# A change to a kernel

A Trainium2 kernel in raw Bass. Each change is traced through the code before it is run; then its result is given, and at the end why.

## The inputs

The reference program's inputs, by name, type and shape:

~~~text
x: float32 [64, 64, 512]
cond_2048: float32 [64, 512]
L0_cond_W_emb: float32 [512, 1024]
L0_cond_b_emb: float32 [1024]
L0_cond_g_norm: float32 [512]
L0_cond_W_qkv: float32 [512, 1536]
L0_cond_g_q: float32 [32]
L0_cond_g_k: float32 [32]
L0_cond_W_out: float32 [512, 512]
L2_cond_W_ih: float32 [512, 1536]
L2_cond_W_hh: float32 [512, 1536]
L2_cond_b_ih: float32 [1536]
L2_cond_b_hh: float32 [1536]
L3_cond_coupling: float32 [512, 512]
L3_cond_bias: float32 [512]
~~~

## The kernel

This version passes the check below. Parts that the changes do not touch are left out, as marked.

~~~python
from contextlib import ExitStack
import concourse.bass as bass
from concourse import mybir
ALU = mybir.AluOpType
ACT = mybir.ActivationFunctionType
AX = mybir.AxisListType
F32 = mybir.dt.float32
F16 = mybir.dt.float16
I32 = mybir.dt.int32
WS = 64.0
PART = 128
EPS = 1e-6
# ... lines 13 to 15 left out
HEADS = 16
# ... lines 17 to 35 left out
        self.before = half - 1 if u == 0 else half
    def later(self, d, count):
        n = self.n + d
        return None if isinstance(n, int) and n >= count else n
def need(eng, sem, value):
# ... lines 41 to 47 stand in the diff
    DH = D // HEADS
    NPAIR = B // 2
    TOK = 2 * T
    assert TOK == PART and KC == 4 and B == 64 and T == 64
    with ExitStack() as ctx:
        def sb(name, shape, dt=F32, stack=ctx):
            return stack.enter_context(nc.sbuf_tensor(name, shape, dt))
        def sem(name, stack=ctx):
            return stack.enter_context(nc.semaphore(name))
        XR = sb("XR", [PART, KC, B, T])
        condT = sb("condT", [PART, KC, B])
        ident = sb("ident", [PART, PART])
        Wx = sb("Wx", [PART, 2, KC, G3], F16)
        later = dict(
            Wih=Wx, Whh=sb("Whh", [PART, 2, KC, G3], F16), Cp=sb("Cp", [PART, 2, KC, D], F16),
            seedRZ=sb("seedRZ", [PART, 2, KC, B]), seedN=sb("seedN", [PART, 2, KC, B]),
            biasF=sb("biasF", [PART, KC, B]), alphas=sb("alphas", [PART, 1]), pshift=sb("pshift", [PART, 1]))
        banks = dict(
            psA=ctx.enter_context(nc.psum_tensor("psA", [PART, 2, D], F32)), psB=ctx.enter_context(nc.psum_tensor("psB", [PART, 2, D], F32)),
            psQ=ctx.enter_context(nc.psum_tensor("psQ", [PART, 3, D], F32)), psO=ctx.enter_context(nc.psum_tensor("psO", [PART, KC, PART], F32)))
        names = ("wih_in marked seeded_rz seeded_n xs_hi xs_ready gi_done rz_done gn_done sig_done an_done bn_done nn_done d_done zd_done h_done "
                 "hs_hi hs_ready X3_done X3b_done V_done W_done Z_done PA_done Q4_done E1_done E2_done T_done B3_done E3_done S_step P_step "
                 "th_done ts_hi ts_ready sq_done w_done r_done f_done q_done qp_done Q_done P_done ob_done")
        S = {n: sem("s_" + n) for n in names.split()}
        x2_done, x2_first = sem("x2_done"), sem("x2_first")
        ts_ = sb("ts", [PART, 2, KC, B], F16)
        first4 = sb("first4", [PART, 4, KC, B])
# ... lines 75 to 85 stand in the diff
    DH = D // HEADS
    NP = B // 2
    N0, N1, N2, N3 = (Pair(NP - d, (NP - d) // 2, (NP - d) % 2) for d in (1, 2, 3, 4))
    FIRST2 = [Pair(n, 0, n) for n in range(2)]
# ... lines 90 to 93 left out
    def sb(name, shape, dt=F32):
        return ctx.enter_context(nc.sbuf_tensor(name, shape, dt))
    def sem(name):
        return sems.enter_context(nc.semaphore(name))
# ... lines 98 to 100 left out
    WT = sb("WT", [PART, KC, 2, B])
    lidx, gqk = sb("lidx", [PART, 1]), sb("gqk", [PART, 1])
    Vt = [sb(f"Vt{u}", [PART, 2, D], F16) for u in range(2)]
    vT, brz = sb("vT", [PART, 10 * KC + 2]), sb("brz", [PART, 2 * KC])
# ... lines 105 to 107 left out
    halves = front[:, 2:4, :].rearrange("p v n -> p (v n)").bitcast(F16).rearrange("p (h i s k) -> p h i s k", h=2, i=2, k=T)
    xa = front[:, 4, :].rearrange("p (c b t) -> p c b t", c=KC, b=2)
    sq = front[:, 5:7, :]
    xn = [front[:, 7 + u, :].bitcast(F16).rearrange("p (i c n) -> p i c n", i=2, c=KC) for u in range(2)]
# ... lines 112 to 122 stand in the diff
    PT = sb("PT", [PART, 2, 2, KC, PART], F16)
    oT = sb("oT", [PART, 2, KC, PART], F16)
    x1 = sb("x1", [PART, 2, 2, KC, 2, T], F16)
    rows = [sb(f"rows{u}", [PART, KC, D], F16) for u in range(2)]
    um = [sb(f"um{u}", [PART, KC, 2, T]) for u in range(2)]
    room = [sb(f"room{u}", [PART, KC * D])[:, :] for u in range(2)]
    E = [room[u][:, 0:KC * D // 2].bitcast(F16).rearrange("p (c n) -> p c n", c=KC) for u in range(2)]
    wo32, cp32 = (r.rearrange("p (c n) -> p c n", c=KC) for r in room)
    stage, split32 = ([room[v][:, (2 + k) * D:(3 + k) * D] for k in range(2)] for v in range(2))
    split = [a.bitcast(F16).rearrange("p (i n) -> p i n", i=2) for a in split32]
    x1_last = [a.rearrange("p v n -> p (v n)").bitcast(F16).rearrange("p (v i c b t) -> p v i c b t", v=2, i=2, c=KC, b=2)
# ... lines 134 to 138 left out
    condtok, igt = (front[0:B, 2 + u, :] for u in range(2))
# ... lines 140 to 143 left out
    psA, psB, psQ, psO = (banks[n] for n in ("psA", "psB", "psQ", "psO"))
    psL = [psQ[:, b, :].rearrange("p (c v t) -> p c v t", v=2, c=KC) for b in range(2)]
    psW = psQ[:, 2, 0:KC * B].rearrange("p (c b) -> p c b", c=KC)
    Elast = [room[u][:, KC * D // 2:].bitcast(F16).rearrange("p (c n) -> p c n", c=KC) for u in range(2)]
    psF0, th0 = (psA[:, n, 0:KC * B].rearrange("p (c b) -> p c b", c=KC) for n in range(2))
    psE = psQ[:, 0, :].rearrange("p (m b) -> p m b", m=2 * KC)
# ... lines 150 to 153 left out
    def last_use(eng, p):
        if p.n == N2.n:
            eng.wait_ge(rs_T, NP)
# ... lines 157 to 163 stand in the diff
        return p.n + 1 if p.n < 2 else p.n - NP + 5
    def of_b(p, b):
# ... lines 166 to 172 stand in the diff
    w1_T, emb_done = sem("w1_T"), sem("emb_done")
    wq_hi, wq_ready, w_scaled = (sem(n) for n in ("wq_hi", "wq_ready", "w_scaled"))
    wv_hi, wv_ready, mod_ready, gain_step = (sem(n) for n in ("wv_hi", "wv_ready", "mod_ready", "gain_step"))
    x_in = [sem(f"x_in{u}") for u in range(2)]
    xr_in = [sem(f"xr_in{u}") for u in range(4)]
    rows_in = [sem(f"rows_in{u}") for u in range(2)]
    um_first, us_first = sem("um_first"), sem("us_first")
    last_blank, x1_moved, last_moved = sem("last_blank"), sem("x1_moved"), sem("last_moved")
    ssx_done, ms_done, lm_done, guess_done, rs_step = (
        sem(n) for n in ("ssx_done", "ms_done", "lm_done", "guess_done", "rs_step"))
    rs_T, xr_done, xa_done, xb_done = sem("rs_T"), sem("xr_done"), sem("xa_done"), sem("xb_done")
    xn_hi, xn_ready = sem("xn_hi"), sem("xn_ready")
# ... lines 185 to 190 stand in the diff
    mix0_done, mix_done, o_hi, o_ready = sem("mix0_done"), sem("mix_done"), sem("o_hi"), sem("o_ready")
    proj_done, x1_done, x1_hi, x1_ready = sem("proj_done"), sem("x1_done"), sem("x1_hi"), sem("x1_ready")
    e_built, samp_done, um_done, us_done = (sem(n) for n in ("e_built", "samp_done", "um_done", "us_done"))
    cp_in, wo_in, wo_plus, wo_hi, wo_lo, cp_hi, cp_lo, wr_hi, wr_lo = (
        sem(n) for n in ("cp_in", "wo_in", "wo_plus", "wo_hi", "wo_lo", "cp_hi", "cp_lo", "wr_hi", "wr_lo"))
    wr_in = [sem(f"wr_in{k}") for k in range(2)]
    ph_done, pl_done, pt_in, exp_half = sem("ph_done"), sem("pl_done"), sem("pt_in"), sem("exp_half")
    wih_out = [sem(f"wih_out{u}") for u in range(2)]
    def wq_piece(k, i):
        return Wqkv[:, i, k % KC, k // KC * D:(k // KC + 1) * D]
# ... lines 201 to 210 left out
    def wr_free(eng, k):
        if k >= 3 * KC + 2:
            eng.wait_ge(wih_out[k % 2], (k - 3 * KC) // 2 * 16)
    def pairs_at(i):
        def pair(d):
            n = i + d
            return Pair(n, n // 2, n % 2) if 0 <= n < NP else None
# ... lines 218 to 222 left out
    def _(sp):
        def load_x(p):
            need(sp, rs_T, p.n - 1)
            sp.dma_start(xtok[p.u][:, :], x[bass.ds(p.n * 2, 2), :, :].rearrange("b t d -> (b t) d")).then_inc(x_in[p.u], 16)
            sp.dma_start(of_pair(p).rearrange("p c b t -> p c (b t)"), x_turned[p.n, :, :, :]).then_inc(xr_in[p.n % 4], 16)
        def load_rows(p, b):
            need(sp, e_built, p.n * 2 + b - 1)
            sp.dma_start(rows[b][:, :, :].rearrange("p c n -> p (c n)"), rows_dram[bass.ds(p.n * 2 + b, 1), :, :]
                         .rearrange("a c n -> (a c n)").partition_broadcast(PART)).then_inc(rows_in[b], 16)
        def move_x1(p):
            x1 = x1_of(p)
            if p.n == 0:
                sp.wait_ge(last_blank, 1)
            if p.n >= N2.n:
                sp.wait_ge(last_blank, p.n - N2.n + 2)
            sp.wait_ge(x1_ready, p.n + 1)
# ... lines 239 to 243 left out
            sp.dma_start(x1[PART - 1:PART, 1, :, 0:KC - 1, :, :].rearrange("p i c b t -> p i (c b t)"),
                         x1[0:1, 0, :, 1:KC, :, :].rearrange("p i c b t -> p i (c b t)")).then_inc(moved, 16)
        def load_wr(k):
            if k < 2:
                sp.wait_ge(cp_lo, KC)
                sp.wait_ge(wo_lo, KC)
            need(sp, wr_lo, k - 1)
            sp.dma_start(stage[k % 2], wr_source(k)).then_inc(wr_in[k % 2], 16)
        def turn_p(p, h):
            sp.wait_ge(pl_done, p.n * 2 + h + 1)
# ... lines 254 to 259 stand in the diff
            sp.dma_start(wih_dram[n // 3 * PART:(n // 3 + 1) * PART, :, n % 3 * D:(n % 3 + 1) * D], split[k % 2][:, :, :])\
                .then_inc(wih_out[k % 2], 16)
        def load_wih(g):
            sp.wait_ge(qkv_done, (NP - 1) * 3 + g + 1)
            if g == 0:
                for u in range(2):
                    sp.wait_ge(wih_out[u], 3 * KC // 2 * 16)
            for i in range(2):
                sp.dma_start(Wih[:, i, :, g * D:(g + 1) * D],
                             wih_dram[:, i, g * D:(g + 1) * D].rearrange("(c p) n -> p c n", p=PART)).then_inc(S_["wih_in"], 16)
        def slot(pair, i):
# ... lines 271 to 275 left out
            if i == 2:
                sp.wait_ge(rows_ready, 1)
                sp.dma_start(rows_dram.rearrange("b c n -> b (c n)"), i0h.rearrange("b c n -> b (c n)")).then_inc(rows_out, 16)
                sp.wait_ge(rows_out, 16)
            if i == NP - 1:
# ... lines 281 to 285 left out
            if i == NP - 1:
                load_wih(1)
                load_wih(2)
            if 0 <= i + 1 - WR_FROM < WR_PIECES:
# ... lines 290 to 295 stand in the diff
        for c in range(KC):
            sp.dma_start(we32[c], W_emb[c * PART:(c + 1) * PART, :]).then_inc(wemb_in[c], 16)
# ... lines 298 to 304 stand in the diff
        load_x(THIRD)
        sp.wait_ge(emb_done, 1)
        sp.dma_start(cp32, coupling_turned.rearrange("(c p) n -> p c n", p=PART)).then_inc(cp_in, 16)
        sp.dma_start(wo32, W_out.rearrange("(c p) n -> p c n", p=PART)).then_inc(wo_in, 16)
        run(sp, slot)
# ... lines 310 to 317 left out
    def _(pool):
        nc.gpsimd.memset(ident[:, :], 0.0).then_inc(consts, 1)
# ... lines 320 to 332 left out
        def low_wv(k):
            pool.wait_ge(wv_hi, k - 2 * KC + 1)
            nc.gpsimd.tensor_tensor(wq_piece(k, 1), wq32_piece(k), wq_piece(k, 0), ALU.subtract).then_inc(wv_ready, 1)
        def add_one_to_wo():
            pool.wait_ge(wo_in, 16)
            for c in range(KC):
                d = wo32[:, c, c * PART:(c + 1) * PART]
                nc.gpsimd.tensor_tensor(d, d, ident[:, :], ALU.add).then_inc(wo_plus, 1)
        def low_wo(c):
            pool.wait_ge(wo_hi, c + 1)
            nc.gpsimd.tensor_tensor(Wo[:, 1, c, :], wo32[:, c, :], Wo[:, 0, c, :], ALU.subtract).then_inc(wo_lo, 1)
# ... lines 344 to 363 left out
        def low_halves(p):
            for h in range(2):
                pool.wait_ge(ph_done, p.n * 2 + h + 1)
                nc.gpsimd.tensor_tensor(halves[:, h, 1, :, :], S[:, 8 * h:8 * h + 8, :], halves[:, h, 0, :, :], ALU.subtract).then_inc(pl_done, 1)
        def low_x1(p):
# ... lines 369 to 372 left out
            nc.gpsimd.tensor_tensor(x1[:, 0, 1, :, :, :].rearrange("p c b t -> p c (b t)"), of_pair(p).rearrange("p c b t -> p c (b t)"),
                                    x1[:, 0, 0, :, :, :].rearrange("p c b t -> p c (b t)"), ALU.subtract).then_inc(x1_ready, 1)
# ... lines 375 to 381 left out
        def low_x(p):
            pool.wait_ge(xn_hi, p.n + 1)
            nc.gpsimd.tensor_tensor(xn[p.u][:, 1, :, :], xa[:, :, :, :].rearrange("p c b t -> p c (b t)"), xn[p.u][:, 0, :, :],
                                    ALU.subtract).then_inc(xn_ready, 1)
# ... lines 386 to 415 left out
        nc.gpsimd.tensor_tensor(hs0[:, 1, :, :], condT[:, :, :], hs0[:, 0, :, :], ALU.subtract).then_inc(S_["hs_ready"], 1)
# ... lines 417 to 428 left out
        nc.gpsimd.tensor_tensor(xs0[:, 1, :], XR[:, :, :, 0].rearrange("p c b -> p (c b)"), xs0[:, 0, :], ALU.subtract)\
            .then_inc(S_["xs_ready"], 1)
        pool.wait_ge(S_["xs_hi"], 2)
        nc.gpsimd.tensor_tensor(xs1[:, 1, :], XR[:, :, :, 1].rearrange("p c b -> p (c b)"), xs1[:, 0, :], ALU.subtract)\
            .then_inc(S_["xs_ready"], 1)
        add_taps(N0, 0, FIRST_T)
        add_taps(N0, 1, FIRST_T)
    @block.scalar
    def _(act):
# ... lines 438 to 443 stand in the diff
            need(act, ms_done, p.n)
            need(act, ssq_done, (p.n - 2) * 2)
# ... lines 446 to 454 stand in the diff
                a(o, t).then_inc(qk_hi, 1)
        def high_wr(k):
            act.wait_ge(wr_in[k % 2], 16 * (k // 2 + 1))
# ... lines 458 to 478 left out
        def squares_qk(p, n):
            act.wait_ge(qkv_done, p.n * 3 + n + 1)
            need(act, ssq_done, p.n * 2 + n - 1)
            if n == 1:
                act.wait_ge(ssx_done, min(p.n + 3, NP))
            a(sq[:, n, :], psQ[:, n, :], ACT.Square).then_inc(sq_done, 1)
# ... lines 485 to 490 left out
        def high_v(p):
            act.wait_ge(qkv_done, p.n * 3 + 3)
            need(act, mix_done, p.n - 1)
            a(Vt[p.u][:, 0, :], psQ[:, 2, :]).then_inc(v_hi, 1)
        def high_halves(p, h):
            act.wait_ge(p_done, p.n * 2 + h + 1)
            need(act, pt_in, p.n * 32)
            a(halves[:, h, 0, :, :], S[:, 8 * h:8 * h + 8, :]).then_inc(ph_done, 1)
        def high_p(p, h):
            act.wait_ge(p_T, p.n - N2.n)
            need(act, mix_done, p.n)
            a(PT[:, h, 0, :, :], psA[:, h, :].rearrange("p (j n) -> p j n", n=PART)).then_inc(pt_hi, 1)
        def exps(p, lo, hi):
            act.wait_ge(mn_done, p.n + 1)
            need(act, pl_done, p.n * 2)
            for s in range(lo, hi):
                e = a(S[:, s, :], psB[:, s // 8, s % 8 * T:(s % 8 + 1) * T], ACT.Exp, scale=-1.0, bias=mn[:, s:s + 1],
                      accum_out=den[:, s:s + 1])
                if s == HEADS // 2 - 1:
                    e.then_inc(exp_half, 1)
            if hi == HEADS:
                e.then_inc(exp_done, 1)
        def exps_at_once(p):
            act.wait_ge(sub_done, short(p))
            a(S[:, :, :], S[:, :, :], ACT.Exp, scale=-1.0).then_inc(exp_done, 1)
# ... lines 516 to 527 left out
                act.wait_ge(w1_T, 1)
            a(x1[:, 0, 0, :, :, :].rearrange("p c b t -> p c (b t)"), of_pair(p).rearrange("p c b t -> p c (b t)")).then_inc(x1_hi, 1)
        def high_x(p):
            act.wait_ge(xb_done, p.n + 1)
# ... lines 532 to 540 stand in the diff
                squares_qk(pair(0), 1)
            if i > 0:
                if p := pair(2):
                    squares_x(p)
# ... lines 545 to 559 left out
            if i == 0:
                high_cp(0)
            if (p := pair(-1)) and p.n > 1:
                exps(p, 0, 2)
# ... lines 564 to 575 stand in the diff
            if i == 1:
                high_cp(2)
            if 0 <= i - WR_FROM < WR_PIECES:
                high_wr(i - WR_FROM)
            if p := pair(-1):
                if p.n < 2:
                    high_halves(p, 0)
                high_halves(p, 1)
        act.wait_ge(condT_in, 16)
# ... lines 585 to 600 left out
        high_wv(2 * KC)
        high_wv(2 * KC + 1)
        high_wq(2 * KC + 2)
# ... lines 604 to 618 stand in the diff
        act.wait_ge(sc_done, NP)
        a(hs0[:, 0, :, :], condT[:, :, :]).then_inc(S_["hs_hi"], 1)
        high_p(N1, 0)
        high_p(N1, 1)
        exps_at_once(N0)
# ... lines 624 to 637 left out
    @block.vector
    def _(dve):
        v = nc.vector
# ... lines 641 to 653 stand in the diff
            need(dve, xn_ready, p.n)
            v.tensor_tensor(xa[:, :, :, :].rearrange("p c b t -> p c (b t)"), of_pair(p).rearrange("p c b t -> p c (b t)"),
                            rsT.unsqueeze(1).broadcast_to([PART, KC, PART]), ALU.mult).then_inc(xr_done, 1)
        def build(p, b):
            dve.wait_ge(rows_in[b], p.n * 16 + 16)
            if p.n < NP - 1:
                need(dve, samp_done, p.n * 2 + b - 1)
            elif b == 1:
# ... lines 662 to 669 left out
        def means(cols, qk, x):
            if x:
                dve.wait_ge(ssx_done, x.n + 1)
            if qk:
                dve.wait_ge(ssq_done, qk.n * 2 + 2)
            v.tensor_scalar(ms[:, cols], ss[:, cols], 1.0 / DH, EPS * WS * WS, ALU.mult, ALU.add).then_inc(ms_done, 1)
        def newton(k, cols):
            m, r, t = ms[:, cols], rs[:, cols], rt[:, cols]
            dve.wait_ge(guess_done, k + 1)
            v.tensor_tensor(t, r, r, ALU.mult).then_inc(rs_step, 1)
            dve.wait_ge(rs_step, k * STEPS + 1)
            v.scalar_tensor_tensor(out=t, in0=t, scalar=-0.5, in1=m, op0=ALU.mult, op1=ALU.mult).then_inc(rs_step, 1)
            dve.wait_ge(rs_step, k * STEPS + 2)
            v.scalar_tensor_tensor(out=r, in0=t, scalar=1.5, in1=r, op0=ALU.add, op1=ALU.mult).then_inc(rs_step, 1)
        def sums_qk(p, n):
            dve.wait_ge(sq_done, p.n * 2 + n + 1)
            v.tensor_reduce(ss[:, n * HEADS:(n + 1) * HEADS], sq[:, n, :].rearrange("p (h d) -> p h d", d=DH), AX.X, ALU.add)\
# ... lines 687 to 697 stand in the diff
        def low_p(p, h):
            dve.wait_ge(pt_hi, (p.n - N1.n) * 2 + h + 1)
            lo = v.tensor_tensor(PT[:, h, 1, :, :], psA[:, h, :].rearrange("p (j n) -> p j n", n=PART),
                                 PT[:, h, 0, :, :], ALU.subtract)
            if h == 1:
                lo.then_inc(pt_ready, 1)
        def least(p):
            dve.wait_ge(sc_done, p.n + 1)
            v.tensor_reduce(mn[:, :], psB[:, :, :].rearrange("p h (s k) -> p (h s) k", k=T), AX.X, ALU.min).then_inc(mn_done, 1)
        def subtract_least(p):
# ... lines 708 to 712 left out
            v.tensor_tensor(S[:, :, :], psB[:, :, :].rearrange("p h (s k) -> p (h s) k", k=T),
                            mn[:, :].unsqueeze(2).broadcast_to([PART, HEADS, T]), ALU.subtract).then_inc(sub_done, 1)
# ... lines 715 to 739 left out
        def low_o(p):
            dve.wait_ge(o_hi, p.n + 1)
            v.tensor_tensor(oT[:, 1, :, :], psO[:, :, :], oT[:, 0, :, :], ALU.subtract).then_inc(o_ready, 1)
        def residual(p):
            dve.wait_ge(proj_done, p.n + 1)
            r = of_pair(p).rearrange("p c b t -> p c (b t)")
            v.scalar_tensor_tensor(out=r, in0=psO[:, :, :], scalar=1.0 / (WS * WS), in1=r,
                                   op0=ALU.mult, op1=ALU.add).then_inc(x1_done, 1)
        def low_wq(k):
            dve.wait_ge(wq_hi, k + 1 if k < 2 * KC else k - 1)
            v.scalar_tensor_tensor(out=wq_piece(k, 1), in0=wq32_piece(k), scalar=WS, in1=wq_piece(k, 0),
                                   op0=ALU.mult, op1=ALU.subtract).then_inc(wq_ready, 1)
        def low_we(c):
            dve.wait_ge(we_hi, c + 1)
            v.scalar_tensor_tensor(out=We[1][:, c, :], in0=we32[c], scalar=WS, in1=We[0][:, c, :],
                                   op0=ALU.mult, op1=ALU.subtract).then_inc(we_lo, 1)
        def low_cp(c):
            dve.wait_ge(cp_hi, c + 1)
            v.scalar_tensor_tensor(out=Cp[:, 1, c, :], in0=cp32[:, c, :], scalar=WS, in1=Cp[:, 0, c, :],
                                   op0=ALU.mult, op1=ALU.subtract).then_inc(cp_lo, 1)
        def low_wr(k):
            dve.wait_ge(wr_hi, k + 1)
            wr_free(dve, k)
# ... lines 763 to 769 stand in the diff
            dve.wait_ge(grid_step, 2)
            v.tensor_scalar(ix, ix, float(D - 1), None, ALU.min).then_inc(grid_step, 1)
        def grid_middle():
# ... lines 773 to 776 left out
        def grid_back():
# ... lines 778 to 780 left out
            v.tensor_tensor(i0, ir, igt, ALU.subtract).then_inc(grid_step, 1)
        def grid_rows():
            dve.wait_ge(grid_step, 7)
            v.tensor_scalar(i0, i0, float(D - 2), None, ALU.min).then_inc(grid_step, 1)
            dve.wait_ge(grid_step, 8)
            for c in range(KC):
                last = v.tensor_scalar(i0h[:, c, :], i0, 1.0, float(-c * PART), ALU.mult, ALU.add)
            last.then_inc(rows_ready, 1)
        def grid_weight():
            v.tensor_tensor(w1, ix, i0, ALU.subtract).then_inc(w1_ready, 1)
        def weights_of_taps():
            dve.wait_ge(w1_T, 1)
            v.tensor_copy(WT[:, :, 1, :], psW)
            v.tensor_scalar(WT[:, :, 0, :], psW, -1.0, 1.0, ALU.mult, ALU.add).then_inc(wt_done, 1)
        def modulation():
# ... lines 796 to 799 left out
            v.scalar_tensor_tensor(out=modA[:, :, :], in0=psE[:, 0:KC, :], scalar=1.0 / WS, in1=along(bemb[:, 0:KC]),
                                   op0=ALU.mult, op1=ALU.add).then_inc(gain_step, 1)
            v.scalar_tensor_tensor(out=modB[:, :, :], in0=psE[:, KC:2 * KC, :], scalar=1.0 / WS, in1=along(bemb[:, KC:2 * KC]),
                                   op0=ALU.mult, op1=ALU.add).then_inc(mod_ready, 1)
            dve.wait_ge(gain_step, 2)
            v.scalar_tensor_tensor(out=modA[:, :, :], in0=modA[:, :, :], scalar=1.0, in1=along(gnorm[:, :]),
                                   op0=ALU.add, op1=ALU.mult).then_inc(mod_ready, 1)
        def modulate_first(p):
            dve.wait_ge(xr_done, 1)
            for mod, op, done in ((modA, ALU.mult, xa_done), (modB, ALU.add, xb_done)):
# ... lines 810 to 813 left out
                    dve.wait_ge(xa_done, 1)
        def low_x_first(p):
            dve.wait_ge(xn_hi, 1)
# ... lines 817 to 825 stand in the diff
            v.tensor_tensor(brz[:, :], bihT[:, 0:2 * KC], bhhT[:, 0:2 * KC], ALU.add).then_inc(gain_step, 1)
            v.tensor_scalar(seedN[:, 0, :, :], along(bhhT[:, 2 * KC:3 * KC], KC), WS, None, ALU.mult)
            v.tensor_scalar(seedN[:, 1, :, :], along(bihT[:, 2 * KC:3 * KC], KC), WS, None, ALU.mult)
            v.tensor_scalar(biasF[:, :, :], along(biasT[:, :], KC), 1.0, None, ALU.mult)
            dve.wait_ge(gain_step, 3)
            v.tensor_scalar(seedRZ[:, :, :, :].rearrange("p g c b -> p (g c) b"), along(brz[:, :], 2 * KC), WS, None, ALU.mult)
        def slot(pair, i):
            x, qk, tap = pair(2), pair(0), pair(-3)
            cols = QK_X if x else QK
            if p := pair(1):
# ... lines 836 to 844 stand in the diff
                grid_back()
            if i == 2:
                grid_rows()
            sums_qk(qk, 0)
# ... lines 849 to 859 left out
            means(cols, qk, x)
# ... lines 861 to 865 left out
            scale_qk(qk)
            if i == 0:
                low_cp(0)
            if (p := pair(-1)) and p.n > 1:
# ... lines 870 to 875 stand in the diff
                    invert_sum(p, 0)
                invert_sum(p, 1)
            if p := pair(-2):
                residual(p)
            low_v(qk)
# ... lines 881 to 891 left out
        v.tensor_tensor(cond16[:, 1, :, :], condT[:, :, :], cond16[:, 0, :, :], ALU.subtract).then_inc(cond_lo, 1)
# ... lines 893 to 911 left out
        for k in range(KC + 1, 2 * KC):
            low_wq(k)
        for k in range(2 * KC + 2, 3 * KC):
# ... lines 915 to 922 stand in the diff
        sums_qk(N0, 1)
        means(QK, N0, None)
        newton(NP + 1, QK)
        scale_qk(N0)
# ... lines 927 to 934 stand in the diff
        residual(N2)
        low_v(N0)
        least(N0)
# ... lines 938 to 962 left out
        v.tensor_tensor(ts_[:, 1, :, :], th0, ts_[:, 0, :, :], ALU.subtract).then_inc(S_["ts_ready"], 1)
        weigh_last_taps(0)
        weigh_last_taps(1)
    @block.tensor
    def _(pe):
        mm = nc.tensor.matmul
# ... lines 969 to 978 stand in the diff
                pe.wait_ge(xn_ready, p.n + 1)
            if n == 0:
                need(pe, qn_done, p.n * 2 - 1)
                need(pe, um_done, p.n * 2 - 7)
            elif n == 1:
                need(pe, qn_done, p.n * 2)
# ... lines 985 to 989 left out
            for c in range(KC):
                if p.n == 0 and n == 2 and c < 2:
                    pe.wait_ge(wv_ready, c + 1)
                elif p.n == 0:
                    pe.wait_ge(wq_ready, n * KC + c + 1 - (2 if n == 2 else 0))
                for t, (i, j) in enumerate(TERMS):
                    last = mm(psQ[:, n, :], xn[p.u][:, i, c, :], Wqkv[:, j, c, n * D:(n + 1) * D],
                              start=(c == 0 and t == 0), stop=(c == KC - 1 and t == 2))
# ... lines 998 to 1004 stand in the diff
                last = nc.tensor.transpose(psA[:, j // 4, j % 4 * PART:(j % 4 + 1) * PART],
# ... lines 1006 to 1012 stand in the diff
            for c in range(4):
                for b in range(2):
                    for t, (i, j) in enumerate(TERMS):
# ... lines 1016 to 1022 stand in the diff
            pe.wait_ge(e_built, p.n * 2 + b + 1)
            if p.n in (N2.n, N0.n):
                pe.wait_ge(last_moved, 48 if p.n == N2.n else 96)
            else:
                pe.wait_ge(x1_moved, min(p.n + 1, N2.n + 1) * 48)
            late = p.later(3, NP)
            need(pe, qn_done, NP * 2 if late is None else late * 2 + b + 1)
            need(pe, um_done, p.n * 2 + b - 1)
            o = psL[b]
            for m in range(KC):
                for c in range(KC):
                    for i in range(2):
                        last = mm(o[:, m, :, :], E_of(p, b)[:, c, m * PART:(m + 1) * PART], x1_of(p)[:, :, i, c, b, :],
                                  start=(c == 0 and i == 0), stop=(c == KC - 1 and i == 1))
            last.then_inc(samp_done, 1)
        def sample_last(b, tap):
            if tap:
                pe.wait_ge(last_moved, 96)
            else:
                pe.wait_ge(x1_ready, NP)
                pe.wait_ge(e_built, N0.n * 2 + b + 1)
                pe.wait_ge(um_done, N0.n * 2 + b - 1)
            for m in range(KC):
                for c in range(KC):
                    for i in range(2):
                        last = mm(psL[b][:, m, tap, :], E_of(N0, b)[:, c, m * PART:(m + 1) * PART], x1_of(N0)[:, tap, i, c, b, :],
                                  start=(c == 0 and i == 0), stop=(c == KC - 1 and i == 1))
            if tap:
                last.then_inc(samp_done, 1)
        def mix(p, b):
# ... lines 1053 to 1061 left out
            rows_ = slice(b * T, (b + 1) * T)
            for c in range(KC):
                for t, (i, k) in enumerate(TERMS):
                    for r in range(4):
                        h = 4 * c + r
                        last = mm(psO[r * DH:(r + 1) * DH, c, b * T:(b + 1) * T],
                                  Vt[p.u][rows_, i, h * DH:(h + 1) * DH],
                                  PT[rows_, r // 2, k, c, (r % 2) * T:(r % 2 + 1) * T], start=(t == 0), stop=(t == 2))
            last.then_inc(mix_done if b else mix0_done, 1)
        def proj(p):
# ... lines 1072 to 1074 left out
            for m in range(KC):
                for c in range(KC):
                    for t, (i, j) in enumerate(TERMS):
                        last = mm(psO[:, m, :], Wo[:, i, c, m * PART:(m + 1) * PART], oT[:, j, c, :],
                                  start=(c == 0 and t == 0), stop=(c == KC - 1 and t == 2))
            last.then_inc(proj_done, 1)
        def turn_rs(p):
# ... lines 1082 to 1084 left out
            nc.tensor.transpose(rsT, rs[:, X].broadcast_to([PART, PART]), ident[:, :]).then_inc(rs_T, 1)
        def embed(c):
            for term in TERMS[0:2], TERMS[2:3]:
                pe.wait_ge(we_lo if term[0][0] else we_hi, c + 1)
                for m in range(2 * KC):
                    for i, j in term:
                        last = mm(psE[:, m, :], We[i][:, c, m * PART:(m + 1) * PART], cond16[:, j, c, :],
                                  start=(c == 0 and m == 0 and (i, j) == (0, 0)), stop=(c == KC - 1 and i == 1), skip_group_check=True)
            return last
        def turn_w1():
            pe.wait_ge(w1_ready, 1)
            pe.wait_ge(v_ready, 3)
            for c in range(KC):
                last = nc.tensor.transpose(psW[:, c, :], w1[:, c * PART:(c + 1) * PART], ident[0:B, 0:B])
            last.then_inc(w1_T, 1)
        def cell_from_condition(part):
# ... lines 1101 to 1105 left out
            for g in range(part * KC, (part + 1) * KC):
                o = psRZ[:, part, g % KC, :] if part < 2 else psN[:, 0, g % KC, :]
                for c in range(KC):
                    for i, j in TERMS:
                        last = mm(o, Whh[:, i, c, g * PART:(g + 1) * PART], hs0[:, j, c, :], start=False, stop=False, skip_group_check=True)
            if part == 2:
                last.then_inc(S_["gn_done"], 1)
        def oscillators_from_condition():
            for i, j in TERMS:
                pe.wait_ge(S_["ts_ready"] if j else S_["ts_hi"], 1)
                for c in range(KC):
                    for m in range(KC):
                        last = mm(psF0[:, m, :], Cp[:, i, c, m * PART:(m + 1) * PART], ts_[:, j, c, :],
# ... lines 1119 to 1126 stand in the diff
            if p := pair(-1):
                scores(p)
            if i == 3:
# ... lines 1130 to 1143 left out
        for c in range(KC):
            last = embed(c)
        last.then_inc(emb_done, 1)
        pe.wait_ge(consts, 2)
# ... lines 1148 to 1154 stand in the diff
        project(N0, 2)
        mix(N2, 0)
        mix(N2, 1)
        turn_qk(N0)
# ... lines 1159 to 1185 left out
def recurrences(nc, sems, ctx, block, banks, S, x2_done, x2_first, ts_, first4, XR, condT, later, out):
    B, T = condT.shape[2], out.shape[0]
    KC = condT.shape[1]
    D = KC * PART
    G3 = 3 * D
    GC = G3 // PART
    def sb(name, shape, dt=F32):
        return ctx.enter_context(nc.sbuf_tensor(name, shape, dt))
    def sem(name):
        return sems.enter_context(nc.semaphore(name))
# ... lines 1196 to 1198 left out
    def two(name, shape, dt=F32):
# ... lines 1200 to 1214 left out
    psRZ, psN, psF, psT, psQ, psH, psE = (bank(*k) for k in (("psB", 0), ("psB", 1), ("psA", 0), ("psA", 1), ("psQ", 0), ("psQ", 1), ("psQ", 2)))
    psS = banks["psO"][:, :, :].rearrange("p c n -> p (c n)").rearrange("p (v c b) -> p v c b", v=2, c=KC)
    th, sq = psT[:, 0, :, :], psQ[:, 0, :, :]
# ... lines 1218 to 1220 left out
    out_sent = [sem(f"out_sent{u}") for u in range(2)]
# ... lines 1222 to 1235 left out
    def _(pe):
        mm = nc.tensor.matmul
        TERMS = ((0, 0), (0, 1), (1, 0))
        def gate_products(W_, src, part, gates):
            for g in gates:
                o = psRZ[:, g // KC, g % KC, :] if g < 2 * KC else psN[:, part, g - 2 * KC, :]
                for c in range(KC):
                    for i, j in TERMS:
                        last = mm(o, W_[:, i, c, g * PART:(g + 1) * PART], src[:, j, c, :], start=False, stop=False, skip_group_check=True)
# ... lines 1245 to 1261 left out
        def stage(t, s):
# ... lines 1263 to 1269 left out
            for c in range(KC):
                for m in range(KC):
                    last = mm(psF[:, s % 2, m, :], Cp[:, 0, c, m * PART:(m + 1) * PART], ts_[:, 1, c, :],
# ... lines 1273 to 1329 left out
        def a(out, in_, f=ACT.Copy, **k):
            return nc.scalar.activation(out, in_, f, **k)
# ... lines 1332 to 1425 left out
    def _(dve):
# ... lines 1427 to 1597 left out
        def last(t):
# ... lines 1599 to 1652 left out
    def _(pool):
        def tt(out, in0, in1, op=ALU.add):
            return nc.gpsimd.tensor_tensor(flat(out), flat(in0), flat(in1), op)
        def low_xs(n):
            pool.wait_ge(S["xs_hi"], n + 1)
            nc.gpsimd.tensor_tensor(xs[:, 1, :, :].rearrange("p c b -> p (c b)"), xr(n), xs[:, 0, :, :].rearrange("p c b -> p (c b)"),
                            ALU.subtract).then_inc(S["xs_ready"], 1)
        def low_h(n, src):
            pool.wait_ge(S["hs_hi"], n + 1)
            tt(hs[:, 1, :, :], src, hs[:, 0, :, :], ALU.subtract).then_inc(S["hs_ready"], 1)
# ... lines 1663 to 1671 left out
        def part_z(n):
# ... lines 1673 to 1675 left out
            tt(en, rz[:, 1, :, :], dn, ALU.mult).then_inc(S["zd_done"], 1)
        def less_p(n):
# ... lines 1678 to 1680 left out
            tt(V, X3b, P, ALU.subtract).then_inc(S["V_done"], 1)
# ... lines 1682 to 1716 left out
    def _(sp):
        def step(t):
            sp.wait_ge(S["ob_done"], t.n + 1)
            rows = LAST_HALF if t.n == T - 1 else PART
            sp.dma_start(out[t.n, 0:rows, :], flat(ob[t.u][0:rows, :, :])).then_inc(out_sent[t.u], 16)
        run(sp, lambda: None, step)
        sp.wait_ge(out_sent[0], T // 2 * 16)
        sp.wait_ge(out_sent[1], (T // 2 + 1) * 16)
def kernel(**inputs):
# ... lines 1726 to 1729 left out
    x, cond = inputs["x"], inputs["cond_2048"]
    B, T, D = x.shape
    KC = D // PART
    vectors = [inputs[n].reshape(-1, PART) for n in ("L0_cond_b_emb", "L0_cond_g_norm", "L2_cond_b_ih", "L2_cond_b_hh", "L3_cond_bias")]
    vectors += [np.tile(inputs[n], PART // inputs[n].shape[0]).reshape(1, PART) for n in ("L0_cond_g_q", "L0_cond_g_k")]
    laid_out = dict(
        x=x,
        x_turned=x.reshape(B // 2, 2, T, KC, PART).transpose(0, 4, 3, 1, 2).reshape(B // 2, PART, KC, 2 * T),
# ... lines 1738 to 1743 stand in the diff
    for name, a in laid_out.items():
        a = np.ascontiguousarray(a)
        arrays[f"in_{name}"] = a
        args.append(nc.dram_tensor(f"in_{name}", a.shape, mybir.dt.from_np(a.dtype), kind="ExternalInput").ap())
    out = nc.dram_tensor("out", (T, PART, KC * B), F32, kind="ExternalOutput").ap()
    rows = nc.dram_tensor("rows_dram", (B, KC, D), F16, kind="Internal").ap()
    wih = nc.dram_tensor("wih_dram", (D, 2, 3 * D), F16, kind="Internal").ap()
    program(nc, *args, out, rows, wih)
    r = run_bass_kernel_spmd(nc, [arrays], core_ids=[0])
    return r.results[0]["out"].reshape(T, PART, KC, B).transpose(3, 0, 2, 1).reshape(B, T, D)
~~~

## The check

Each version is built for the chip and then run in the instruction-level simulator with its race detector on. The run must end, and the outputs must be finite and agree with the reference within bounds. A version can fail by a data race, a semaphore race, a deadlock, NaN or inf, wrong values, a read of memory that it has not written, or a refusal by the build. The simulator fills memory that was never written with NaN and refuses most reads of bytes that still belong to an earlier tile. The race detector takes semaphore waits and drains, with what follows from them, as order. Queue order serves between TensorE's matmuls and transposes, except in the row-tile case below; on another engine it does not order a compute instruction's write after an earlier compute instruction's read, whatever the distance. It also counts as data races, when nothing orders them, two engines on one PSUM bank and 32-partition quadrant, reads included; two matmuls from different row tiles of one tiling mode into one bank and quadrant; and two Pool instructions in which different Q7 cores both read or both write the same 16 partitions, the cores being counted from each operand's start partition. A wait on an engine's compute instruction covers its earlier compute instructions. Most reads of SBUF or PSUM bytes last written under another tensor's name are refused, padding included.

## Change 1, to the kernel above

~~~diff
--- before.py
+++ after.py
@@ -41,7 +41,7 @@
     if isinstance(value, int) and value <= 0:
         return
     eng.wait_ge(sem, value)
-def program(nc, x, x_turned, cond, cond_turned, vectors, W_emb, W_qkv, W_out, W_ih, W_hh, coupling_turned, out, rows_dram, wih_dram):
+def program(nc, x, x_turned, cond, cond_turned, vectors, gains, W_emb, W_qkv, W_out, W_ih, W_hh, coupling_turned, out, rows_dram, wih_dram):
     B, T, D = x.shape
     KC = D // PART
     G3 = W_ih.shape[1]
@@ -75,11 +75,11 @@
         block = ctx.enter_context(nc.Block())
         with ExitStack() as s:
             attention_and_sampling(nc, ctx, s, block, banks, S, x2_done, x2_first, ts_, first4, XR, condT, ident, Wx, later, x, x_turned, cond, cond_turned,
-                                   vectors, W_emb, W_qkv, W_out, W_ih, W_hh, coupling_turned, rows_dram, wih_dram)
+                                   vectors, gains, W_emb, W_qkv, W_out, W_ih, W_hh, coupling_turned, rows_dram, wih_dram)
         with ExitStack() as s:
             recurrences(nc, ctx, s, block, banks, S, x2_done, x2_first, ts_, first4, XR, condT, later, out)
 def attention_and_sampling(nc, sems, ctx, block, banks, S_, x2_done, x2_first, ts_, first4, XR, condT, ident, Wx, later, x, x_turned, cond, cond_turned,
-                           vectors, W_emb, W_qkv, W_out, W_ih, W_hh, coupling_turned, rows_dram, wih_dram):
+                           vectors, gains, W_emb, W_qkv, W_out, W_ih, W_hh, coupling_turned, rows_dram, wih_dram):
     B, T, D = x.shape
     KC = D // PART
     G3 = W_ih.shape[1]
@@ -112,11 +112,14 @@
     QK, X, QK_X = slice(0, 2 * HEADS), slice(2 * HEADS, 2 * HEADS + 1), slice(0, 2 * HEADS + 1)
     ss, ms, lm, rs, rt = (sb(n, [PART, 2 * HEADS + 1]) for n in ("ss", "ms", "lm", "rs", "rt"))
     qn = sb("qn", [PART, 2, D])
-    qkT = first4[:, :, :, :].rearrange("p a c b -> p (a c b)").bitcast(F16).rearrange("p (i v c n) -> p i v c n", i=2, v=2, c=KC)
+    qkh = qn[:, :, :].rearrange("p v n -> p (v n)").bitcast(F16).rearrange("p (v i n) -> p v i n", v=2, i=2)
+    gain_row = sb("gain_row", [PART, D])
+    qkT = first4[:, :, :, :].rearrange("p a c b -> p (a c b)").bitcast(F16).rearrange("p (v i c n) -> p v i c n", i=2, v=2, c=KC)
     hs0 = first4[:, 0, :, :].rearrange("p c b -> p (c b)").bitcast(F16).rearrange("p (i c b) -> p i c b", i=2, c=KC)
     xs0, xs1 = (first4[:, k, :, :].rearrange("p c b -> p (c b)").bitcast(F16).rearrange("p (i n) -> p i n", i=2) for k in (1, 3))
     Q0 = first4[:, 2, :, :]
     S = sb("S", [PART, HEADS, T])
+    gains2 = S[:, :, :].rearrange("p s k -> p (s k)").rearrange("p (v n) -> p v n", v=2)
     mn = sb("mn", [PART, HEADS])
     den = sb("den", [PART, HEADS])
     rden = sb("rden", [PART, HEADS])
@@ -157,7 +160,7 @@
         elif p.n == N1.n:
             eng.wait_ge(qkv_done, NP * 3)
         else:
-            eng.wait_ge(qk_T, NP)
+            eng.wait_ge(qk_in, 32 * (NP - 1))
     def E_of(p, b):
         return Elast[b] if p.n == NP - 1 else E[b]
     def short(p):
@@ -166,7 +169,7 @@
         return XR[:, :, p.n * 2 + b, :]
     def of_pair(p):
         return XR[:, :, p.n * 2:p.n * 2 + 2, :]
-    cond_in, condT_in, vectors_in = sem("cond_in"), sem("condT_in"), sem("vectors_in")
+    condT_in, vectors_in = sem("condT_in"), sem("vectors_in")
     wemb_in, wqkv_in = [sem(f"wemb_in{c}") for c in range(KC)], [sem(f"wqkv_in{k}") for k in range(2 * KC)]
     cond_hi, cond_lo, we_hi, we_lo, wt_done = (sem(n) for n in ("cond_hi", "cond_lo", "we_hi", "we_lo", "wt_done"))
     consts, grid_step, rows_ready, rows_out, w1_ready = (sem(n) for n in ("consts", "grid_step", "rows_ready", "rows_out", "w1_ready"))
@@ -185,6 +188,7 @@
     qkv_done, sq_done, ssq_done, qn_done = sem("qkv_done"), sem("sq_done"), sem("ssq_done"), sem("qn_done")
     v_hi, v_ready = sem("v_hi"), sem("v_ready")
     qk_T, qk_hi, qk_ready = sem("qk_T"), sem("qk_hi"), sem("qk_ready")
+    q_gained, qk_low, qk_in = sem("q_gained"), sem("qk_low"), sem("qk_in")
     sc_done, mn_done, sub_done, exp_done, den_done, rden_done, p_done = (
         sem(n) for n in ("sc_done", "mn_done", "sub_done", "exp_done", "den_done", "rden_done", "p_done"))
     p_T, pt_hi, pt_ready = sem("p_T"), sem("pt_hi"), sem("pt_ready")
@@ -254,6 +258,11 @@
             need(sp, mix_done, p.n)
             sp.dma_start_transpose(PT[:, h, :, :, :].rearrange("p i j n -> p (i j) n"), halves[:, h, :, :, :].rearrange("p i s k -> p (i s k)"))\
                 .then_inc(pt_in, 16)
+        def turn_qk(p, n):
+            sp.wait_ge(qk_low, p.n * 2 + n + 1)
+            need(sp, sc_done, p.n)
+            sp.dma_start_transpose(qkT[:, n, :, :, :].rearrange("p i c n -> p (i c) n"), qkh[:, n, :, :].rearrange("p i n -> p (i n)"))\
+                .then_inc(qk_in, 16)
         def store_wih(k):
             sp.wait_ge(wr_lo, k + 1)
             n = k - 3 * KC
@@ -290,6 +299,9 @@
                 load_wr(i + 1 - WR_FROM)
             if 3 * KC <= i - 1 - WR_FROM < WR_PIECES:
                 store_wih(i - 1 - WR_FROM)
+            if i < NP - 1:
+                turn_qk(pair(0), 0)
+                turn_qk(pair(0), 1)
             if p := pair(-2):
                 load_rows(p, 1)
         sp.dma_start(condT[:, :, :], cond_turned).then_inc(condT_in, 16)
@@ -298,7 +310,6 @@
         for k in range(3 * KC):
             if k == 0:
                 load_x(FIRST2[0])
-                sp.dma_start(condtok, cond).then_inc(cond_in, 16)
             if k == KC:
                 load_x(FIRST2[1])
             sp.dma_start(wq32_piece(k), W_qkv[k % KC * PART:(k % KC + 1) * PART, k // KC * D:(k // KC + 1) * D]).then_inc(wq_sem(k), 16)
@@ -438,6 +449,8 @@
         def a(out, in_, f=ACT.Copy, **k):
             return nc.scalar.activation(out, in_, f, **k)
         act.dma_start(vT[:, :], vectors).then_inc(vectors_in, 16)
+        act.dma_start(gains2.rearrange("p v n -> p (v n)"), gains.rearrange("v n -> (v n)").partition_broadcast(PART)).then_inc(vectors_in, 16)
+        act.dma_start(condtok, cond).then_inc(vectors_in, 16)
         nc.scalar.add_instruction(mybir.InstLoadActFuncSet(name=nc.get_next_instruction_name(), act_func_set_id=LN_EXP_SET))
         def squares_x(p):
             act.wait_ge(x_in[p.u], p.half * 16 + 16)
@@ -446,9 +459,13 @@
             need(act, ssx_done, p.n)
             a(sq[:, 1, :], xtok[p.u][:, :], ACT.Square, scale=X_SCALE, accum_out=ss[:, X]).then_inc(ssx_done, 1)
         def high_qk(p, n):
-            act.wait_ge(qk_T, p.n + 1)
+            act.wait_ge(qn_done if n else q_gained, p.n * 2 + 2 if n else p.n + 1)
+            need(act, qk_in, p.n * 32)
+            a(qkh[:, n, 0, :], psA[:, n, :]).then_inc(qk_hi, 1)
+        def high_qk_turned(p, n):
+            act.wait_ge(qk_T, 1)
             need(act, sc_done, p.n)
-            o, t = qkT[:, 0, n, :, :], psA[:, n, :].rearrange("p (c n) -> p c n", c=KC)
+            o, t = qkT[:, n, 0, :, :], psA[:, n, :].rearrange("p (c n) -> p c n", c=KC)
             if n == 0:
                 a(o, t, scale=gqk[:, 0:1]).then_inc(qk_hi, 1)
             else:
@@ -532,9 +549,6 @@
             need(act, qkv_done, (p.n - 1) * 3)
             a(xn[p.u][:, 0, :, :], xa[:, :, :, :].rearrange("p c b t -> p c (b t)")).then_inc(xn_hi, 1)
         def slot(pair, i):
-            if p := pair(-1):
-                high_qk(p, 0)
-                high_qk(p, 1)
             if i == 0:
                 squares_qk(pair(0), 0)
                 squares_x(THIRD)
@@ -564,12 +578,16 @@
             if p := pair(-2):
                 high_o(p)
             guess(i + 2, QK_X if pair(2) else QK)
-            if p := pair(-1):
-                if p.n > 1:
-                    exps(p, 2, HEADS)
-                    high_halves(p, 0)
-                else:
-                    exps_at_once(p)
+            p = pair(-1)
+            if p and p.n > 1:
+                exps(p, 2, HEADS // 2)
+            high_qk(pair(0), 0)
+            high_qk(pair(0), 1)
+            if p and p.n > 1:
+                exps(p, HEADS // 2, HEADS)
+                high_halves(p, 0)
+            elif p:
+                exps_at_once(p)
             if i == 1:
                 high_wo(2)
             high_v(pair(0))
@@ -604,15 +622,13 @@
         high_wq(2 * KC + 3)
         for i in range(NP - 1):
             slot(*pairs_at(i))
-        high_qk(N1, 0)
-        high_qk(N1, 1)
         squares_qk(N0, 0)
         high_x1(N3)
         squares_qk(N0, 1)
         guess(NP + 1, QK)
         high_o(N2)
-        high_qk(N0, 0)
-        high_qk(N0, 1)
+        high_qk_turned(N0, 0)
+        high_qk_turned(N0, 1)
         high_v(N0)
         exps_at_once(N1)
         high_x1(N2)
@@ -641,13 +657,16 @@
         STEPS = 3
         def low_qk(p, n):
             dve.wait_ge(qk_hi, p.n * 2 + n + 1)
+            v.tensor_tensor(qkh[:, n, 1, :], psA[:, n, :], qkh[:, n, 0, :], ALU.subtract).then_inc(qk_low, 1)
+        def low_qk_turned(p, n):
+            dve.wait_ge(qk_hi, p.n * 2 + n + 1)
             need(dve, sc_done, p.n)
             t = psA[:, n, :].rearrange("p (c n) -> p c n", c=KC)
             if n == 0:
-                v.scalar_tensor_tensor(out=qkT[:, 1, 0, :, :], in0=t, scalar=gqk[:, 0:1],
+                v.scalar_tensor_tensor(out=qkT[:, 0, 1, :, :], in0=t, scalar=gqk[:, 0:1],
                                        in1=qkT[:, 0, 0, :, :], op0=ALU.mult, op1=ALU.subtract)
             else:
-                v.tensor_tensor(qkT[:, 1, 1, :, :], t, qkT[:, 0, 1, :, :], ALU.subtract).then_inc(qk_ready, 1)
+                v.tensor_tensor(qkT[:, 1, 1, :, :], t, qkT[:, 1, 0, :, :], ALU.subtract).then_inc(qk_ready, 1)
         def scale_x(p):
             dve.wait_ge(rs_T, p.n + 1)
             dve.wait_ge(xr_in[p.n % 4], p.n // 4 * 16 + 16)
@@ -687,11 +706,14 @@
                 .then_inc(ssq_done, 1)
         def scale_qk(p):
             dve.wait_ge(rs_step, (p.n + 3) * STEPS)
-            need(dve, qk_T, p.n)
+            to = sq if p.n == NP - 1 else psA
             for n in range(2):
-                v.tensor_tensor(qn[:, n, :].rearrange("p (h d) -> p h d", d=DH), psQ[:, n, :].rearrange("p (h d) -> p h d", d=DH),
+                v.tensor_tensor(to[:, n, :].rearrange("p (h d) -> p h d", d=DH), psQ[:, n, :].rearrange("p (h d) -> p h d", d=DH),
                                 rs[:, n * HEADS:(n + 1) * HEADS].unsqueeze(2).broadcast_to([PART, HEADS, DH]), ALU.mult)\
                     .then_inc(qn_done, 1)
+                if n == 0 and p.n < NP - 1:
+                    dve.wait_ge(qn_done, p.n * 2 + 1)
+                    v.tensor_tensor(psA[:, 0, :], psA[:, 0, :], gain_row[:, :], ALU.mult).then_inc(q_gained, 1)
         def low_v(p):
             dve.wait_ge(v_hi, p.n + 1)
             v.tensor_tensor(Vt[p.u][:, 1, :], psQ[:, 2, :], Vt[p.u][:, 0, :], ALU.subtract).then_inc(v_ready, 1)
@@ -763,7 +785,7 @@
             v.scalar_tensor_tensor(out=wr_piece(k, 1), in0=stage[k % 2], scalar=WS, in1=wr_piece(k, 0),
                                    op0=ALU.mult, op1=ALU.subtract).then_inc(wr_lo, 1)
         def grid_front():
-            dve.wait_ge(cond_in, 16)
+            dve.wait_ge(vectors_in, 48)
             v.tensor_scalar(ix, condtok, 1.0, 0.5, ALU.add, ALU.mult).then_inc(grid_step, 1)
             dve.wait_ge(grid_step, 1)
             v.tensor_scalar(ix, ix, float(D - 1), 0.0, ALU.mult, ALU.max).then_inc(grid_step, 1)
@@ -817,9 +839,11 @@
             v.tensor_tensor(xn[p.u][:, 1, :, :], xa[:, :, :, :].rearrange("p c b t -> p c (b t)"), xn[p.u][:, 0, :, :],
                             ALU.subtract).then_inc(xn_ready, 1)
         def gains():
-            dve.wait_ge(vectors_in, 16)
+            dve.wait_ge(vectors_in, 48)
             v.tensor_scalar(gnorm[:, :], gnorm[:, :], WS, None, ALU.mult).then_inc(gain_step, 1)
             v.tensor_scalar(gqk[:, :], gq[:, 0:1], gq[:, 1:2], -float(DH) ** -0.5, ALU.mult, ALU.mult)
+            v.scalar_tensor_tensor(out=gain_row[:, :], in0=gains2[:, 0, :], scalar=-float(DH) ** -0.5, in1=gains2[:, 1, :],
+                                   op0=ALU.mult, op1=ALU.mult)
         def seeds():
             def along(vector, n):
                 return vector.unsqueeze(2).broadcast_to([PART, n, B])
@@ -836,9 +860,6 @@
                 scale_x(p)
             if i == 1:
                 grid_middle()
-            if p := pair(-1):
-                low_qk(p, 0)
-                low_qk(p, 1)
             if tap:
                 build(tap, 0)
             if i == 1:
@@ -870,6 +891,8 @@
                 invert_sum(p, 0)
             if tap:
                 build(tap, 1)
+            low_qk(qk, 0)
+            low_qk(qk, 1)
             if p := pair(-1):
                 if p.n < 2:
                     sum_p(p)
@@ -915,8 +938,6 @@
             low_wq(k)
         for i in range(NP - 1):
             slot(*pairs_at(i))
-        low_qk(N1, 0)
-        low_qk(N1, 1)
         build(N3, 0)
         sums_qk(N0, 0)
         least(N1)
@@ -927,8 +948,8 @@
         build(N3, 1)
         low_o(N2)
         subtract_least(N1)
-        low_qk(N0, 0)
-        low_qk(N0, 1)
+        low_qk_turned(N0, 0)
+        low_qk_turned(N0, 1)
         sum_p(N1)
         invert_sum(N1, 0)
         invert_sum(N1, 1)
@@ -969,10 +990,10 @@
         TERMS = ((0, 0), (0, 1), (1, 0))
         def turn_qk(p):
             pe.wait_ge(qn_done, p.n * 2 + 2)
-            need(pe, qk_ready, p.n)
+            pe.wait_ge(qk_low, p.n * 2)
             for n in range(2):
                 for c in range(KC):
-                    last = nc.tensor.transpose(psA[:, n, c * PART:(c + 1) * PART], qn[:, n, c * PART:(c + 1) * PART], ident[:, :])
+                    last = nc.tensor.transpose(psA[:, n, c * PART:(c + 1) * PART], sq[:, n, c * PART:(c + 1) * PART], ident[:, :])
             last.then_inc(qk_T, 1)
         def project(p, n):
             if n == 0:
@@ -998,7 +1019,7 @@
             last.then_inc(qkv_done, 1)
         def turn_p(p):
             pe.wait_ge(p_done, p.n * 2 + 2)
-            need(pe, qk_ready, NP)
+            pe.wait_ge(qk_ready, 1)
             if p.n == N0.n:
                 pe.wait_ge(pt_ready, 1)
             for j in range(HEADS // 2):
@@ -1006,7 +1027,10 @@
                                            S[:, 2 * j:2 * j + 2, :].rearrange("p h k -> p (h k)"), ident[:, :])
             last.then_inc(p_T, 1)
         def scores(p):
-            pe.wait_ge(qk_ready, p.n + 1)
+            if p.n == NP - 1:
+                pe.wait_ge(qk_ready, 1)
+            else:
+                pe.wait_ge(qk_in, 32 * (p.n + 1))
             late = min(p.n + 3, NP)
             pe.wait_ge(xr_done, late)
             need(pe, exp_done, p.n)
@@ -1016,7 +1040,7 @@
                         for r in range(4):
                             rows_ = slice(r * DH, (r + 1) * DH)
                             last = mm(psB[(r % 2) * T:(r % 2 + 1) * T, r // 2, (c * 2 + b) * T:(c * 2 + b + 1) * T],
-                                      qkT[rows_, i, 0, c, b * T:(b + 1) * T], qkT[rows_, j, 1, c, b * T:(b + 1) * T],
+                                      qkT[rows_, 0, i, c, b * T:(b + 1) * T], qkT[rows_, 1, j, c, b * T:(b + 1) * T],
                                       start=(t == 0), stop=(t == 2))
             last.then_inc(sc_done, 1)
         def sample(p, b):
@@ -1119,8 +1143,6 @@
                                   start=(c == 0 and m == 0 and (i, j) == (0, 0)), stop=(c == KC - 1 and i == 1), skip_group_check=True)
             last.then_inc(S_["f_done"], 1)
         def slot(pair, i):
-            if p := pair(-1):
-                turn_qk(p)
             project(pair(0), 0)
             if i == 0:
                 turn_rs(FIRST2[1])
@@ -1148,7 +1170,6 @@
         turn_rs(FIRST2[0])
         for i in range(NP - 1):
             slot(*pairs_at(i))
-        turn_qk(N1)
         project(N0, 0)
         scores(N1)
         project(N0, 1)
@@ -1738,6 +1759,7 @@
         cond=cond,
         cond_turned=cond.T.reshape(KC, PART, B).transpose(1, 0, 2),
         vectors=np.concatenate(vectors, axis=0).T,
+        gains=np.stack([np.tile(inputs[n], D // inputs[n].shape[0]) for n in ("L0_cond_g_q", "L0_cond_g_k")]),
         W_emb=inputs["L0_cond_W_emb"], W_qkv=inputs["L0_cond_W_qkv"], W_out=inputs["L0_cond_W_out"],
         W_ih=inputs["L2_cond_W_ih"], W_hh=inputs["L2_cond_W_hh"], coupling_turned=inputs["L3_cond_coupling"].T)
     arrays, args = {}, []
~~~

### Trace

1. Hunks in order.
 - Signatures and calls gain `gains`.
 - `qkh` is an F16 view of `qn`; `gain_row` is new (2 KiB per partition); `qkT` axes become (v i c n); `gains2` is a view of `S`.
 - `last_use` for N0 waits on `qk_in`; `cond_in` goes; `q_gained`, `qk_low`, `qk_in` are new.
 - SP: `turn_qk` by DMA transpose, slots 0 to NP-2. The `condtok` load moves to ACT, beside the `gains2` load.
 - ACT: `high_qk` reads token-major `psA`; `high_qk_turned` serves N0; `exps` is split at head 8.
 - DVE: `low_qk`, `low_qk_turned`, `scale_qk` into `psA` (N0: `sq`), and `gains()` also fills `gain_row`.
 - PE: `turn_qk` only for N0, from `sq`; `turn_p` and `scores` waits and indices change.
 - Host: `gains` array.

2. Arguments and names. `laid_out` inserts `gains` after `vectors`, and the signature has it there. `def gains()` is local to the DVE function, so the ACT function still sees the DRAM argument. The array is [2, 512], flattened to 1024 and broadcast to 128 rows; `gains2` is 16*64 = 1024 fp32. Shapes agree.

3. Start-up loads. Three DMAs increment `vectors_in` by 16 each. Could a wait pass on a mixture? Both printed waits ask for 48, the full total. Whether a left-out line waits on 16 is not visible. `gains2` sits in `S`, whose first printed compute write is `subtract_least(0)` on DVE in slot 1. That is a write after a DVE read, but the `rs_step` waits in `newton` and `scale_qk` of slot 0 wait on later DVE instructions and cover `gains()`. The same waits cover `gain_row` before it is read.

4. `scale_qk(p)`, p=0: DVE writes psA bank 0 (`qn_done` 1), waits for `qn_done` 1, multiplies bank 0 by `gain_row` (`q_gained` 1), then writes bank 1 (`qn_done` 2). The in-place product has one PSUM tensor and one SBUF tensor; output is fp32. Both are legal. The `qn_done` total per pair stays 2, so `project` and `sample` counts stand: `need(pe, qn_done, p.n * 2 - 1)` still means that psQ bank 0 was read.

5. ACT against DVE on psA. `high_qk(p,0)` waits for `q_gained` p+1 and reads bank 0 while DVE may write bank 1: different banks. `high_qk(p,1)` waits for `qn_done` 2p+2. `low_qk(p,n)` waits for `qk_hi` 2p+n+1 and so reads a bank that ACT has left. Does `scale_qk(p+1)` overwrite psA too early? ACT's reads are covered by `low_qk`'s `qk_hi` waits. DVE's own reads are not ordered by queue, but `dve.wait_ge(rs_step, (p.n + 3) * STEPS)` names `newton` instructions issued after `low_qk(p)`. Closed.

6. `qkh` reuse. Pair 1: ACT waits for `qk_in` 32, both transposes of pair 0. The low halves come behind `qk_hi`, so they inherit that wait. SP waits for `qk_low` 2p+n+1, which covers high and low. The two transposes in flight share `qk_in`, but every wait uses 32 per pair, and pair p+1 cannot issue before pair p is complete, since its high part waits on it. The totals are exact: 32, 64, ..., 992.

7. `qkT` reuse. SP has `need(sp, sc_done, p.n)`; for p=30 that is 30, so `scores(29)` is done. `first4` is now written in slot 0 rather than slot 1. Could start-up staging still be there? `qk_low` of pair 0 follows `project(0, 0..2)`, which waits for the `wq_ready` and `wv_ready` pieces, so weight splitting is finished by then.

8. Transpose layout. Input row (i n) has 1024 F16; output is [128, 8, 128] as (i c) by token, the same form as the P transpose. Feature c*128+r*32+d goes to partition r*32+d, slot (i,c), as `scores` reads with `qkT[rows_, 0, i, c, ...]` and `qkT[rows_, 1, j, c, ...]`. The dtype is two bytes, the target is SBUF, the issuer is HWDGE. All printed transposes are issued by SP, so one stream, as the skill demands.

9. Gain. Previously q was scaled per partition by `gqk` = -gq*gk/sqrt(32). Now q is scaled per column by `gain_row`, the same product tiled over heads. N0 keeps the partition form after PE transposes, without `gain_row`: the `if n == 0 and p.n < NP - 1` skips it. Each pair is gained once.

10. Deadlock, middle slot i=10. ACT: exps of pair 9 for heads 0 to 7 raise `exp_half`, then `high_qk(10)`, then heads 8 to 15. DVE: `scale_qk(10)`, `invert_sum(9,0)` fed by `exp_half`, `build(7,1)`, `low_qk(10)`, then `invert_sum(9,1)`. ACT gives `exp_half` before it waits for `q_gained`, and DVE needs nothing of heads 8 to 15 before `low_qk`. `build(7,1)` needs rows loaded by SP in slot 9 behind `turn_qk(9)`, which needs `low_qk(9)`, an earlier DVE slot. PE `scores(9)` in slot 10 needs `qk_in` 320, whose transposes need `sc_done` 9 from slot 9. No cycle. In slots 1 and 2, `exps_at_once` follows `high_qk` and DVE's `sum_p` follows `low_qk`: consistent. In slot 0 `p` is None and both branches are skipped.

11. Tail, NP=32. SP turns pairs 0 to 30; `scores(N1)` (n=30) waits for 992, reachable. `scale_qk(N0)` writes `sq`, whose reads by `sums_qk` are covered by `rs_step`; no later `squares_x` exists. PE `turn_qk(N0)` waits for `qn_done` 64 and `qk_low` 62, the last DVE read of psA for N1. `high_qk_turned` waits for `qk_T` 1 and `sc_done` 31. `low_qk_turned` waits for `qk_hi` 63 and 64, then `qk_ready` becomes 1. `turn_p(N1)` waits for exactly that before overwriting psA. `scores(N0)` waits for `qk_ready` 1.

12. `last_use` for N0. The old wait `qk_T` NP marks the end of reads of `qn`. Now `qn` is last read by the transposes of pair 30, hence 32*31 = 992. N0 itself sits in `sq`. Which buffer each `x1_last` takes is in left-out lines; N1's guard on `qkv_done` would not have fitted `sq`, since `sq` is used after it.

13. Space. `gain_row` adds 2048 bytes. `Wqkv`, `Wo`, `modA` and others are allocated or aliased in left-out lines, so no total can be formed; this remains an open risk.

14. Weighing. No printed line shows a fault. The riskiest new access is DVE writing psA in `scale_qk(p+1)` after its own `low_qk(p)` read; the `rs_step` wait closes it. `qkh` against the DMA reads is closed by `need(act, qk_in, p.n * 32)`. Residual doubt lies in SBUF space and unseen waits. The forecast is a pass.

Verdict before the run: it passes the check (chance of passing: 81 in 100).

### Result

The version passed the check. It also gave the right result on a Trainium2 chip.

## Why change 1 passed

A near version deadlocked:

~~~text
DeadlockException: Deadlock detected!
simulate(): machine quiescent with 17 timeline(s) still parked — deadlock:
  core 0 I-1672: parked on SemWait { wait: SyncWait { sync_type: semaphore, id: 231, ant_name: Some("x1_hi"), wait_mode: sem_ge_imm, wait_value: Some(31), wait_reg: None }, receive_overhead_ns: 35 }
  core 0 I-17179: parked on SemWait { wait: SyncWait { sync_type: semaphore, id: 191, ant_name: Some("last_moved"), wait_mode: sem_ge_imm, wait_value: Some(48), wait_reg: None }, receive_overhead_ns: 12 }
[cut]
~~~

From that version to this one:

~~~diff
--- before.py
+++ after.py
@@ -300,6 +300,7 @@
             if 3 * KC <= i - 1 - WR_FROM < WR_PIECES:
                 store_wih(i - 1 - WR_FROM)
-            turn_qk(pair(0), 0)
-            turn_qk(pair(0), 1)
+            if i < NP - 1:
+                turn_qk(pair(0), 0)
+                turn_qk(pair(0), 1)
             if p := pair(-2):
                 load_rows(p, 1)
~~~

Sync runs one slot more than ACT, DVE and PE. The DVE calls `low_qk(qk, 0)` and `low_qk(qk, 1)` inside `for i in range(NP - 1)`, so pairs 0 to 30 bring `qk_low` to 62. N0, pair 31, takes `low_qk_turned`, which never increments `qk_low`. The Sync slot also has work at `i == NP - 1`. There `pair(0)` is N0, and `turn_qk` would wait for 31 * 2 + 0 + 1 = 63, a value that nobody produces. `if i < NP - 1:` keeps that call out.

The near version lacked only this guard. Sync would stop in slot 31, and everything queued behind it would never issue. The message fits: one instruction waits for `last_moved` 48, the amount that `sample` asks for N2 and that only Sync's x1 moves supply; another waits for `x1_hi` 31, likely further down the same chain. The printed part does not show Sync's own wait, and the place of Sync's N2 move is left out, so this link is likely rather than shown.

The rule comes from the code: a `wait_ge` above the final count never passes, and a queue stops behind it. The other counts agree: `scores(N1)` waits for 32 * 31 = 992, which 62 transposes of 16 supply, and N0 uses `qk_ready` 1.

The trace in hindsight. Step 11 decided it: "SP turns pairs 0 to 30", with `qk_low` ending at 62 and `qk_in` at 992. Step 1 noted the range but no step asked what Sync's slot 31 would wait for, so the guard's role went unstated; step 10's deadlock test took only early and middle slots. Step 7 says "weight splitting is finished by then"; that could hold for `W_emb` and `W_qkv` at most, since `high_cp(2)` and `high_wo(2)` run in slot 1 and `high_wr` later. Its reason is also wrong by the printed waits: `qk_low` of pair 0 follows `scale_qk`, whose `rs_step` chain goes back through the squares of parts 0 and 1 only, so it needs `project(0, 0)` and `project(0, 1)` but not `project(0, 2)`, the one that waits for `wv_ready`. What else used `first4` at start-up is left out. Steps 12 and 13 also rested on left-out lines, as did the wait behind `exp_half` in step 10. The result settles the space doubt and, for the simulator's check, those unseen waits; the separate chip run gave the right result.

To carry over. When one slice of a pipelined loop keeps the old path while the rest move to a new engine, compare each engine's last trip: the waiter in the longer loop must not ask for a count above the final one that the shorter loops, with what follows them, raise.
